# A change to a kernel

A Trainium2 kernel in Tile. Each change is traced through the code before it is run; then its result is given, and at the end why.

## The inputs

From the reference program:

~~~python
kernel_name = 'mk_gnn_resnorm_d2_gnn_r8_43d098'
~~~

The reference program's inputs, by name, type and shape:

~~~text
x: float32 [6250, 128]
src: int32 [100000]
dst: int32 [100000]
edge_attr_64: float32 [100000, 64]
edge_weight: float32 [100000]
L0_gnn_Wm: float32 [257, 128]
L0_gnn_bm: float32 [128]
L0_gnn_W1: float32 [256, 128]
L0_gnn_b1: float32 [128]
L0_gnn_W2: float32 [128, 128]
L0_gnn_b2: float32 [128]
L1_gnn_node_att_W: float32 [3, 128, 128]
L1_gnn_rel_att_W: float32 [3, 128, 128]
L1_gnn_rel_att_W1: float32 [3, 64, 128]
L1_gnn_rel_att_b1: float32 [3, 128]
L1_gnn_rel_att_W2: float32 [3, 128]
L1_gnn_rel_att_b2: float32 [3]
L1_gnn_node_fc_W: float32 [128, 128]
L1_gnn_node_fc_b: float32 [128]
L1_gnn_edge_fc_W: float32 [64, 64]
L1_gnn_edge_fc_b: float32 [64]
L1_gnn_out_fc_W: float32 [256, 128]
L1_gnn_out_fc_b: float32 [128]
L1_gnn_gate_W: float32 [128, 1]
L1_gnn_gate_b: float32 [1]
~~~

## The kernel

This version passes the check below. Parts that the changes do not touch are left out, as marked.

~~~python
import heapq
import math
from contextlib import ExitStack
import numpy as np
import concourse.bacc as bacc
import concourse.bass as bass
import concourse.tile as tile
from concourse import mybir
from concourse.bass_utils import run_bass_kernel_spmd
F32 = mybir.dt.float32
BF16 = mybir.dt.bfloat16
I32 = mybir.dt.int32
AF = mybir.ActivationFunctionType
ALU = mybir.AluOpType
AX = mybir.AxisListType
ET = mybir.EngineType
PSUM = bass.MemoryType.PSUM
DRAM = bass.MemoryType.DRAM
P = 128
W = 32
WS = 24
CH = 4
PADV = 1 << 20
NEG = -1.0e37
FAR = 1.0e27
BIG = 2.0**96
EPS = 1e-5
ds = bass.ds
class Dims:
    def __init__(self, n, e):
        self.N, self.E = n, e
        self.NT = -(-n // P)
        self.TR = -(-e // P)
        self.C = -(-self.TR // CH)
        self.G = -(-self.C // 4)
        self.TT = self.G * 16
        self.KT = -(-self.TT // P)
        self.done = [
            min(self.C, math.ceil((e * math.sqrt(min(1.0, P * (t + 1) / n)) + 1100) / 512))
            for t in range(self.NT - 1)
        ] + [self.C]
def body(tc, d, o, io):
    nc = tc.nc
    N, E, NT, TR, C, G, TT, KT = d.N, d.E, d.NT, d.TR, d.C, d.G, d.TT, d.KT
    NW = N + W
    ctx = ExitStack()
    with ctx:
        dram = ctx.enter_context(tc.tile_pool(name="dram", bufs=1, space=DRAM))
        big = ctx.enter_context(tc.tile_pool(name="big", bufs=1))
        cst = ctx.enter_context(tc.tile_pool(name="cst", bufs=1))
        w2 = ctx.enter_context(tc.tile_pool(name="w2", bufs=2))
        w1 = ctx.enter_context(tc.tile_pool(name="w1", bufs=1))
        sm = ctx.enter_context(tc.tile_pool(name="sm", bufs=4))
        pp = ctx.enter_context(tc.tile_pool(name="pp", bufs=1, space=PSUM))
        pool = {}
        l0x = ExitStack()
        l0 = l0x.enter_context(tc.tile_pool(name="l0", bufs=2))
        p0 = l0x.enter_context(tc.tile_pool(name="p0", bufs=1, space=PSUM))
        Pd = dram.tile([N, P], F32, name="Pd")
        Hd = dram.tile([N, P], F32, name="Hd")
        Bd = dram.tile([N, P], F32, name="Bd")
        Md = dram.tile([P * KT, P], BF16, name="Md")
        Ed = dram.tile([3, P * KT * P], BF16, name="Ed")
        Vd = dram.tile([P * KT, 6, P], BF16, name="Vd")
        T = big.tile([P, 5, NW], F32, name="T")
        hT = big.tile([P, NW], F32, name="hT")
        def load(name, shape, dt=F32, pool=None):
            t = (pool or cst).tile(shape, dt, name="c_" + name, bufs=1)
            nc.sync.dma_start(t, io[name])
            return t
        srcT = load("srcT", [P, TT], I32)
        xTs = {}
        Ws = load("Ws", [P, P], pool=l0)
        ident = load("ident", [P, P])
        U = big.tile([P, TT, 3], F32, name="U")
        Dmd = dram.tile([P, P * KT], BF16, name="Dmd")
        Ds = l0.tile([P, P * KT], BF16, name="Ds", bufs=1)
        gt = cst.tile([P, NT], F32, name="gt")
        for t in range(NT):
            n = min(P, N - t * P)
            xt = l0.tile([P, P], F32, tag="g", name="xt", bufs=10)
            nc.sync.dma_start(xt, io["xT"][:, t * P : (t + 1) * P])
            ps = p0.tile([P, P], F32, tag="t", name="psP", bufs=o["t0"])
            nc.tensor.matmul(ps[:n], xt[:, :n], Ws, start=True, stop=True)
            pr = l0.tile([P, P], F32, tag="g", name="pr", bufs=10)
            nc.vector.tensor_copy(pr[:n], ps[:n])
            nc.sync.dma_start(Pd[t * P : t * P + n], pr[:n])
        iot = load("iota", [P, W])
        ones = cst.tile([P, W], F32, name="ones")
        nc.vector.memset(ones, 1.0)
        ones3 = cst.tile([3, P], BF16, name="ones3")
        nc.vector.memset(ones3, 1.0)
        onesb = l0.tile([P, P], BF16, name="onesb", bufs=1)
        nc.vector.memset(onesb, 1.0)
        flat = T[:, 2:5, :].rearrange("p a b -> p (a b)")
        class Scratch:
            at = 0
            def tile(self, shape, dt, name=None, tag=None):
                k = math.prod(shape[1:])
                w = -(-k * (2 if dt == BF16 else 4) // 4)
                v = flat[: shape[0], self.at : self.at + w]
                self.at += w
                assert self.at <= 3 * NW
                if dt != F32:
                    v = v.bitcast(dt)[:, :k]
                if len(shape) == 3:
                    v = v.rearrange("p (a b) -> p a b", b=shape[2])
                if len(shape) == 4:
                    v = v.rearrange("p (a b c) -> p a b c", b=shape[2], c=shape[3])
                return v
        pro = Scratch()
        if True:
            dn = pro.tile([P, KT, P], I32, name="dn")
            nc.sync.dma_start(dn, io["dn"])
            dx = pro.tile([P, KT, P], I32, name="dx")
            nc.sync.dma_start(dx, io["dp"])
            D = pro.tile([P, KT, P], F32, name="D")
            X = pro.tile([P, KT, P], F32, name="X")
            Y = pro.tile([P, KT, P], BF16, name="Y")
            V = pro.tile([P, KT, 6, P], BF16, name="V")
            bn = pro.tile([P, KT], I32, name="bn")
# ... lines 122 to 127 left out
            dy = pro.tile([P, KT, P], I32, name="dy")
            nc.sync.dma_start(dy, io["dx"])
            nc.vector.tensor_tensor(X, dn, dy, op=ALU.not_equal)
            Z = pro.tile([P, KT, P], F32, name="Z")
# ... lines 132 to 134 left out
            Dm = pro.tile([P, P * KT], BF16, name="Dm")
            for a, b in ((D, Dm), (X, Ds)):
                for k in range(KT):
                    ps = p0.tile([P, P], F32, tag="t", name="psT", bufs=o["t0"])
# ... lines 139 to 148 left out
            ew = pro.tile([P, KT, P], F32, name="ew")
            nc.sync.dma_start(ew, io["ew"])
            for i in range(3):
                Y = pro.tile([P, KT, P], BF16, name="Y", tag="Y")
# ... lines 153 to 156 left out
            def split3(name, k, f):
                a = pro.tile([k, f], F32, name="s3a", tag="s3a")
                nc.sync.dma_start(a, io[name])
                out = []
                for i in range(3):
                    h = pro.tile([k, f], BF16, name=f"s3h{i}", tag=f"s3h{i}")
                    nc.vector.tensor_copy(h, a)
                    if i < 2:
                        nc.vector.tensor_tensor(a, a, h, op=ALU.subtract)
                    out.append(h)
                return out
            ww9 = l0.tile([9, P], BF16, name="ww9", bufs=1)
# ... lines 169 to 171 left out
            b2r = l0.tile([3, P], BF16, name="b2r", bufs=1)
            for j, h in enumerate(split3("b2", 1, P)):
                nc.sync.dma_start(b2r[j : j + 1], h)
            fbr = cst.tile([3, P + 1], BF16, name="fbr")
            for j, h in enumerate(split3("fgb", 1, P + 1)):
                nc.sync.dma_start(fbr[j : j + 1], h)
            Wd = load("Wd", [P, P], pool=l0)
            W1a = load("W1a", [P, P], pool=l0)
            W1b = load("W1b", [P, P], pool=l0)
            W2 = load("W2", [P, P], pool=l0)
            fgW = load("fgW", [P, P + 1])
            cols = load("cols", [P, 3])
            bm, b1, fcb = cols[:, 0:1], cols[:, 1:2], cols[:, 2:3]
            outb = cst.tile([P, P], F32, name="outb")
            nc.sync.dma_start(outb, io["outb"].to_broadcast([P, P]))
            Jf = pro.tile([24, P], F32, name="Jf")
            nc.sync.dma_start(Jf, io["J"])
            J = cst.tile([24, P], BF16, name="J")
            nc.vector.tensor_copy(J, Jf)
            PM = load("PM", [P, 2])
            Wf = cst.tile([P, 3, P], F32, name="Wf")
            w2p = cst.tile([P, 3, W], F32, name="w2p")
            nc.vector.memset(w2p, 0.0)
            b1f = cst.tile([P, 3], F32, name="b1f")
            nc.sync.dma_start(b1f, io["rb1"])
            efWT = pro.tile([64, P], F32, name="efWT")
            nc.sync.dma_start(efWT[:, 0:64], io["efWT"])
            nc.sync.dma_start(efWT[:, 64:128], io["efWT"])
            efb = pro.tile([64, 1], F32, name="efb")
            nc.sync.dma_start(efb, io["efb"])
            w2c = pro.tile([P, 3], F32, name="w2c")
            nc.sync.dma_start(w2c, io["rW2"])
            rw1 = pro.tile([64, 3, P], F32, name="rw1")
            nc.sync.dma_start(rw1, io["rW1"].rearrange("m i f -> i m f"))
            for m in range(3):
                nc.vector.tensor_copy(w2p[:, m, m : m + 1], w2c[:, m : m + 1])
                ps = p0.tile([P, P], F32, tag="t", name="psW", bufs=o["t0"])
                nc.tensor.matmul(ps, efWT, rw1[:, m, :], start=True, stop=True)
                nc.vector.tensor_copy(Wf[:, m, :], ps)
                ps = p0.tile([P, P], F32, tag="t", name="psW", bufs=o["t0"])
                nc.tensor.matmul(ps[:, 0:1], rw1[:, m, :], efb, start=True, stop=True)
                nc.vector.tensor_tensor(b1f[:, m : m + 1], b1f[:, m : m + 1], ps[:, 0:1], op=ALU.add)
            b2h = cst.tile([P, 1], F32, name="b2h")
            nc.vector.memset(b2h, 0.0)
            for q in range(4):
                nc.sync.dma_start(b2h[32 * q : 32 * q + 3], io["rb2"])
            nc.vector.tensor_scalar(b2h, b2h, 0.5, None, op0=ALU.mult)
            half = cst.tile([P, 1], F32, name="half")
            nc.vector.memset(half, 0.5)
            Wc = cst.tile([P, 4, P], F32, name="Wc")
            oW = pro.tile([P, 2, P], F32, name="oW")
            nc.sync.dma_start(oW, io["oW"].rearrange("(a i) f -> i a f", a=2))
            wt = pro.tile([P, 6, P], F32, name="wt")
# ... lines 225 to 228 left out
            for c in range(4):
                ps = p0.tile([P, P], F32, tag="t", name="psW", bufs=o["t0"])
                nc.tensor.matmul(ps, wt[:, 0 if c == 0 else c + 2], oW[:, 0 if c == 0 else 1], start=True, stop=True)
                nc.vector.tensor_scalar(Wc[:, c, :], ps, 1.0 / 3.0, None, op0=ALU.mult)
        nc.vector.memset(T, 0.0)
        nc.vector.memset(hT[:, N:NW], 0.0)
        def stats(x, n, g=0.25):
            s = sm.tile([P, 6], F32, name="bs")
            nc.vector.bn_stats(s[:n], x)
            yield 0.35
            mv = sm.tile([P, 2], F32, name="mv")
            nc.vector.bn_aggr(mv[:n], s[:n])
            yield g
            v = sm.tile([P, 1], F32, name="lv")
            nc.vector.tensor_scalar(v[:n], mv[:n, 1:2], EPS, None, op0=ALU.add)
            yield g
            y = sm.tile([P, 1], F32, name="ly")
            nc.vector.tensor_scalar(y[:n].bitcast(I32), v[:n].bitcast(I32), -0.5, float(0x5F3759DF), op0=ALU.mult, op1=ALU.add)
            yield g
            a = sm.tile([P, 1], F32, name="la")
            for _ in range(3):
                nc.vector.scalar_tensor_tensor(a[:n], y[:n], y[:n], v[:n], op0=ALU.mult, op1=ALU.mult)
                yield g
                nc.vector.tensor_scalar(a[:n], a[:n], -0.5, 1.5, op0=ALU.mult, op1=ALU.add)
                yield g
                nc.vector.tensor_tensor(y[:n], y[:n], a[:n], op=ALU.mult)
                yield g
            return mv, y
        def node1(t):
            n = min(P, N - t * P)
            s = slice(t * P, t * P + n)
            xt = l0.tile([P, P], F32, bufs=2, tag="xt", name="xt")
            nc.sync.dma_start(xt, io["xT"][:, t * P : (t + 1) * P])
            yield 3.0
            pn = p0.tile([P, 4, P], F32, tag="N", name="pn", bufs=2)
            nc.tensor.matmul(pn[:, 0, :n], Wd, xt[:, :n], start=True, stop=True)
            fl = l0.tile([P, P], F32, bufs=2, tag="fl", name="fl")
            nc.vector.tensor_copy(fl[:, :n], T[:, 0, s])
            yield 0.5
            ag = l0.tile([P, P], F32, bufs=1, tag="ag", name="ag")
# ... lines 269 to 276 left out
            hid = l0.tile([P, P], F32, bufs=1, tag="hid", name="hid")
# ... lines 278 to 284 left out
            x1 = l0.tile([P, P], F32, bufs=1, tag="x1", name="x1")
            nc.vector.tensor_scalar(x1[:n], pn[:n, 2, :], mv[:n, 0:1], y[:n], op0=ALU.subtract, op1=ALU.mult)
            yield 0.6
            pm = p0.tile([P, 4, P], F32, tag="N", name="pm", bufs=2)
# ... lines 289 to 291 left out
            xT1 = l0.tile([P, P], F32, bufs=1, tag="xT1", name="xT1")
# ... lines 293 to 298 left out
            hr = l0.tile([P, P], F32, bufs=1, tag="hr", name="hr")
            nc.scalar.activation(hr[:n], pm[:n, 2, :], AF.Copy)
            nc.sync.dma_start(Hd[s], hr[:n])
            g = sm.tile([P, 4], F32, name="g")
# ... lines 303 to 314 left out
            B1 = l0.tile([P, P], F32, bufs=1, tag="B1", name="B1")
# ... lines 316 to 321 left out
        def mlp():
            def loads(c):
                if c % 2 == 0 and c < 4 * G:
                    ef = w2.tile([P, 512], F32, tag="ef", name="ef")
                    nc.sync.dma_start(ef, io["ef"][:, (c // 2) * 512 : (c // 2 + 1) * 512])
                    efs[c // 2] = ef
            def step(c, m, psw, last):
                h, k = c % 2, c % 4
                ef = efs[c // 2]
                ps = pool["t"].tile([P, 512], F32, tag="t", name="pst", bufs=pool["tb"])
                nc.tensor.matmul(ps, Wf[64 * h : 64 * h + 64, m, :], ef[64 * h : 64 * h + 64, :], start=True, stop=True)
                yield 1.0
                tr = w2.tile([P, 512], F32, tag="tr", name="tr")
                nc.scalar.activation(tr, ps, AF.Relu, bias=b1f[:, m : m + 1])
                yield max(0.8, pool["pace"])
                for q in range(4):
                    nc.tensor.matmul(
                        psw[W * q : W * q + W, k, :], w2p[:, m, :], tr[:, q * P : (q + 1) * P],
                        start=(m == 0), stop=(m == 2), tile_position=(0, W * q), skip_group_check=True,
                    )
                if not last:
                    return
                yield 0.6
                ex = w1.tile([P, 4, P], F32, tag="ex", name="ex")
                nc.scalar.activation(ex, psw, AF.Tanh, bias=b2h, scale=0.5)
                yield 0.7
                nc.scalar.activation(ex, ex, AF.Exp, bias=half, scale=0.5)
                yield 0.9
                pu = pool["t"].tile([P, 4, 4, W], F32, tag="t", name="pu", bufs=pool["tb"])
                for i in range(4):
                    nc.tensor.transpose(pu[:, i], ex[:, i, :], ident)
                yield 0.7
                t0 = 4 * (c - 3)
                nc.vector.tensor_copy(U[:, t0 : t0 + 16, :].rearrange("e (s q) m -> e s q m", q=4), pu[:, :, :, 0:3])
                made[0] = c + 1
            efs = {}
            loads(0)
            for c in range(4 * G):
                if c % 4 == 0:
                    psw = pp.tile([P, 4, P], F32, tag="W", name="psw", bufs=1)
                for m in range(3):
                    if m == 1:
                        loads(c + 1)
                    plan.add(step(c, m, psw, m == 2 and c % 4 == 3), plan.now, True)
                    yield pool["pace"]
        def regs(bsl, t0, k, eng):
            return nc.values_load_multi_w_load_instructions(
                bsl[0:1, t0 % 16 : t0 % 16 + k], engines=[eng], min_val=0, max_val=N - 1,
                skip_runtime_bounds_check_because="node indices lie in range",
            )[1]
        def gathers(src, pl, bufs):
            for c in range(C):
                gs[c] = []
                for t in range(min(CH, TR - c * CH)):
                    g = pl.tile([P, P], F32, tag="g", name="g", bufs=bufs)
                    nc.gpsimd.indirect_dma_start(
                        out=g, out_offset=None, in_=src[:, :],
                        in_offset=bass.IndirectOffsetOnAxis(ap=srcT[:, c * CH + t : c * CH + t + 1], axis=0),
                    )
                    gs[c].append(g)
                yield PER
        def chunks0():
            def load(c):
                if c % 4 == 0:
                    bsl = l0.tile([1, 16], I32, tag="bsl", name="bsl")
                    nc.sync.dma_start(bsl, io["bF"][:, c * CH : c * CH + 16])
                    bsls[c // 4] = bsl
                es = l0.tile([9, 512], BF16, tag="es", name="es", bufs=2)
                for i in range(3):
                    nc.sync.dma_start(es[3 * i : 3 * i + 3], Ed[i : i + 1, c * 512 : c * 512 + 512].to_broadcast([3, 512]))
                ms = l0.tile([P, 512], BF16, tag="ms", name="ms", bufs=3)
                nc.sync.dma_start(ms, Md.rearrange("t e -> (t e)")[c * 512 : c * 512 + 512].unsqueeze(0).to_broadcast([P, 512]))
                return es, ms
            def one(c):
                nt = min(CH, TR - c * CH)
                f = nt * P
                es, ms = load(c)
                yield LEAD
                pa = p0.tile([P, 512], F32, tag="A", name="pa", bufs=1)
                nc.tensor.matmul(pa[:, :f], ww9, es[:, :f], start=True, stop=False)
                for t in range(nt):
                    nc.tensor.matmul(pa[:, t * P : (t + 1) * P], gs[c][t], ident, start=False, stop=(t == nt - 1), is_transpose=True)
                yield 1.0
                R = l0.tile([P, 512], F32, tag="R", name="R")
                nc.vector.tensor_tensor_scan(
                    R[:, :f], ms[:, :f], pa[:, :f], 0.0 if c == 0 else prev[0], op0=ALU.add, op1=ALU.max
                )
                prev[0] = R[:, f - 1 : f]
                yield 1.7
                pb = p0.tile([P, CH, P], F32, tag="B", name="pb", bufs=1)
                for t in range(nt):
                    nc.tensor.transpose(pb[:, t], R[:, t * P : (t + 1) * P], ident)
                yield 0.7
                RB = l0.tile([P, CH, P], F32, tag="RB", name="RB")
                nc.scalar.activation(RB[:, :nt], pb[:, :nt], AF.Copy)
                Sel = l0.tile([P, CH, WS], F32, tag="Sel", name="Sel")
                Selb = l0.tile([P, CH, WS], BF16, tag="Selb", name="Selb")
                for z in (Sel, Selb):
                    nc.vector.tensor_tensor(
                        z[:, :nt], iot[:, :WS].unsqueeze(1).to_broadcast([P, nt, WS]),
                        Ds[:, c * CH : c * CH + nt].unsqueeze(2).to_broadcast([P, nt, WS]), op=ALU.is_equal,
                    )
                    yield 0.3
                yield 0.9
                pc = p0.tile([P, CH, 2, WS], F32, tag="O", name="pc", bufs=1)
                nc.tensor.matmul(pc[:, :nt, 0, :], onesb, Selb[:, :nt], start=True, stop=True)
                for t in range(nt):
                    nc.tensor.matmul(pc[:, t, 1, :], RB[:, t], Sel[:, t], start=True, stop=True)
                yield 1.0
                bs = regs(bsls[c // 4], c * CH, nt, ET.DVE)
                for t in range(nt):
                    nc.vector.tensor_copy(T[:, 0:2, ds(bs[t], WS)], pc[:, t])
                    yield 0.35
                if True:
                    for t in range(NT):
                        if d.done[t] == c + 1:
                            last[0] = max(plan.now, last[0] + 2 * PER)
                            plan.add(node1(t), last[0])
            bsls, prev = {}, [None]
            for c in range(C):
                plan.add(one(c), plan.now)
                yield PER
        def node2(t):
            n = min(P, N - t * P)
            s = slice(t * P, t * P + n)
            B1 = l1.tile([P, P], F32, bufs=2, tag="xt", name="B1l")
            nc.sync.dma_start(B1[:n], Bd[s])
            st = l1.tile([P, 5, P], F32, bufs=1, tag="st", name="st")
            nc.vector.tensor_copy(st[:, :, :n], T[:, :, s])
            yield 1.0
            pz = p1.tile([P, 4, P], F32, tag="N", name="pz", bufs=1)
            nc.tensor.transpose(pz[:n, 0, :], st[:, 0, :n], ident)
            yield 0.5
            rz = sm.tile([P, 4], F32, name="rz")
            nc.vector.tensor_scalar(rz[:n], pz[:n, 0, :].rearrange("p (c j) -> p c j", c=4)[:, :, 0], 1e-30, None, op0=ALU.max)
            yield 0.3
            nc.vector.reciprocal(rz[:n], rz[:n])
            yield 0.3
            py = p1.tile([P, 4, P], F32, tag="N", name="py", bufs=1)
            for c in range(4):
                nc.tensor.matmul(py[:n, c, :], st[:, 1 + c, :n], Wc[:, c, :], start=True, stop=True)
            yield 1.3
            y = l1.tile([P, P], F32, bufs=1, tag="y", name="y")
            for c in range(4):
                nc.vector.scalar_tensor_tensor(y[:n], py[:n, c, :], rz[:n, c : c + 1], outb[:n] if c == 0 else y[:n], op0=ALU.mult, op1=ALU.add)
                yield 0.45
            nc.scalar.activation(y[:n], y[:n], AF.Relu, scale=gt[:n, t : t + 1])
# ... lines 469 to 472 left out
            m = sm.tile([P, 1], F32, name="nm")
            nc.vector.scalar_tensor_tensor(m[:n], mv[:n, 0:1], -1.0, r[:n], op0=ALU.mult, op1=ALU.mult)
            yield 0.5
            ov = l1.tile([P, P], F32, bufs=1, tag="ov", name="ov")
            nc.scalar.activation(ov[:n], y[:n], AF.Identity, bias=m[:n], scale=r[:n])
            yield 0.6
            nc.sync.dma_start(io["out"][s], ov[:n])
        def chunks1():
            Dm = l1.tile([P, P * KT], BF16, name="Dm", bufs=1)
            nc.sync.dma_start(Dm, Dmd)
            ERs = []
            for i in range(2):
                er = l1.tile([P, CH, WS + 2], F32, tag=f"ER{i}", name=f"ER{i}", bufs=1)
# ... lines 486 to 488 left out
            def load(c):
                if c % 4 == 0 and c < C:
                    vs = l1.tile([24, 4, P], BF16, tag="vs", name="vs")
                    nc.sync.dma_start(vs, Vd[c * CH : c * CH + 16].rearrange("(c t) r e -> (t r) c e", t=4))
                    bsl = l1.tile([P, 17], I32, tag="bsl", name="bsl")
                    nc.sync.dma_start(bsl, io["bF"][:, c * CH : c * CH + 17].to_broadcast([P, 17]))
                    cq = l1.tile([P, 17], F32, tag="cq", name="cq")
                    slabs[c // 4] = vs, bsl, cq
            def one(c):
                nt = min(CH, TR - c * CH)
                t0, q = c * CH, W * nt
                tq = t0 % 16
                if c == 0:
                    load(0)
                if c % 4 == 2:
                    load(c + 2)
                yield LEAD - 1.5
                vs, bsl, cq = slabs[c // 4]
                WH = l1.tile([P, CH, W], F32, tag="WH", name="WH")
                bs = regs(bsl, t0, nt + 1, ET.Activation)
                for t in range(nt):
                    nc.scalar.activation(WH[:, t, :], hT[:, ds(bs[t], W)], AF.Copy)
                    nc.scalar.activation(WH[:, t, W - 1 : W], hT[:, ds(bs[t + 1], 1)], AF.Copy)
                    yield 0.4
                yield 1.5 - 0.4 * nt
                ph = p1.tile([P, CH, P], F32, tag="A", name="ph", bufs=1)
                for t in range(nt):
                    nc.tensor.transpose(ph[:, t], gs[c][t], ident)
                yield 0.9
                HT = l1.tile([P, CH, P], F32, tag="HT", name="HT")
                nc.scalar.activation(HT[:, :nt], ph[:, :nt], AF.Copy)
                if c % 4 == 0:
                    nc.vector.tensor_tensor(cq[:, 1:17], bsl[:, 0:16], bsl[:, 1:17], op=ALU.not_equal)
                yield 0.5
                if c % 4 == 0:
                    nc.vector.tensor_scalar(cq[:, 1:17], cq[:, 1:17], FAR, None, op0=ALU.mult)
                yield 0.9
                ps = p1.tile([P, 3, P], F32, tag="B", name="ps", bufs=o["b"])
                for t in range(nt):
                    nc.tensor.matmul(
                        ps[W * t : W * t + W, 0], J[:, W * t : W * t + W], vs[:, c % 4, :],
                        start=True, stop=False, tile_position=(0, W * t), skip_group_check=True,
                    )
                for t in range(nt):
                    nc.tensor.matmul(
                        ps[W * t : W * t + W, 0], WH[:, t, :], HT[:, t],
                        start=False, stop=True, tile_position=(0, W * t), skip_group_check=True,
                    )
                yield 1.0
                nm = sm.tile([P, 2], F32, name="nmx")
                nc.vector.tensor_reduce(nm[:q, 0:1], ps[:q, 0], axis=AX.X, op=ALU.max)
                yield 0.35
                nc.vector.tensor_scalar(nm[:q, 1:2], nm[:q, 0:1], -1.0, FAR, op0=ALU.mult, op1=ALU.min)
                if c % 4 == 0:
                    if c == 0:
                        nc.vector.memset(cq[:, 0:1], FAR)
                    else:
                        nc.vector.tensor_copy(cq[:, 0:1], slabs[c // 4 - 1][2][:, 16:17])
                yield 0.6
                Pm = l1.tile([P, P], F32, tag="Pm", name="Pm")
                nc.scalar.activation(Pm[:q], ps[:q, 0], AF.Exp, bias=nm[:q, 1:2])
                nc.tensor.transpose(ps[:, 1, :q], nm[:q, 1:2].to_broadcast([q, P]), ident[:q, :q])
                yield 0.9
                nR = ps[:, 1, :q].rearrange("p (t j) -> p t j", j=W)
                nc.vector.tensor_tensor_scan(
                    cq[:, tq + 1 : tq + nt + 1], cq[:, tq + 1 : tq + nt + 1], nR[:, :, W - 1], cq[:, tq : tq + 1],
                    op0=ALU.add, op1=ALU.min,
                )
                yield 0.3
                DD = sm.tile([P, CH, 3], F32, name="DD")
                mn = sm.tile([P, CH], F32, name="mn")
                cp = cq[:, tq : tq + nt]
                nc.vector.tensor_tensor(mn[:, :nt], cp, nR[:, :, 0], op=ALU.min)
                nc.tensor.transpose(ps[:, 2, :q], Pm[:q], ident[:q, :q])
                yield 0.3
                nc.vector.tensor_tensor(DD[:, :nt, 1], mn[:, :nt], cp, op=ALU.subtract)
                nc.vector.tensor_tensor(DD[:, :nt, 2], mn[:, :nt], nR[:, :, 0], op=ALU.subtract)
                yield 0.25
                nc.vector.tensor_tensor(DD[:, :nt, 0], DD[:, :nt, 1], PM[:, 0:1].to_broadcast([P, nt]), op=ALU.mult)
                yield 0.5
                ER = ERs[c % 2]
                nc.scalar.activation(ER[:, :nt, 0:3], DD[:, :nt], AF.Exp)
                Mt = l1.tile([P, CH, WS], F32, tag="Mt", name="Mt", bufs=1)
                nc.vector.tensor_tensor(
                    Mt[:, :nt], iot[:, :WS].unsqueeze(1).to_broadcast([P, nt, WS]),
                    Dm[:, t0 : t0 + nt].unsqueeze(2).to_broadcast([P, nt, WS]), op=ALU.is_equal,
                )
                yield 0.7
                S = l1.tile([P, CH, 4, WS], F32, tag="S", name="S")
                nc.vector.tensor_tensor(
                    S[:, :nt, 0, :], ps[:, 2, :q].rearrange("p (t j) -> p t j", j=W)[:, :, 0:WS], ER[:, :nt, 2 : 2 + WS], op=ALU.mult
                )
                yield 0.2
                assert made[0] > c
                nc.vector.tensor_tensor(
                    S[:, :nt, 1:4, :], Mt[:, :nt].unsqueeze(2).to_broadcast([P, nt, 3, WS]),
                    U[:, t0 : t0 + nt, :].unsqueeze(3).to_broadcast([P, nt, 3, WS]), op=ALU.mult,
                )
                yield 0.9
                pos = []
                for h in range(0, nt, 2):
                    po = p1.tile([P, 2, 5, WS], F32, tag="O", name="po", bufs=2)
                    for k in range(4):
                        nc.tensor.matmul(
                            po[W * k : W * k + W, :, 0, :], ones[:, 0:W], S[:, h : h + 2, k, :], start=True, stop=True,
                            tile_position=(0, W * k), skip_group_check=True,
                        )
                    for t in (h, h + 1):
                        nc.tensor.matmul(
                            po[:, t - h, 1:5, :].rearrange("p c j -> p (c j)"), gs[c][t], S[:, t].rearrange("p c j -> p (c j)"),
                            start=True, stop=True, skip_group_check=True,
                        )
                    pos.append(po)
                    yield 0.6
                yield 0.4
                bs = regs(bsl, t0, nt, ET.DVE)
                for t in range(nt):
                    a = T[:, 0:2, ds(bs[t], 1)]
                    nc.vector.tensor_tensor(a, a, ER[:, t, 0:2].unsqueeze(2), op=ALU.mult)
                    yield 0.25
                    a = T[:, :, ds(bs[t], WS)]
                    nc.vector.tensor_tensor(a, a, pos[t // 2][:, t % 2], op=ALU.add)
                    yield 0.25
                for t in range(NT):
                    if d.done[t] == c + 1:
                        last[0] = max(plan.now, last[0] + 2 * PER)
                        plan.add(node2(t), last[0])
            for c in range(C):
                plan.add(one(c), plan.now)
                yield PER
        PER, LEAD = o["per"], 8.0
        plan = Plan()
        last = [0.0]
        gs = {}
        mg = mlp()
        pool.update(t=p0, tb=o["t0"], pace=PER / (3 * o["m0"]))
        with tc.manual_schedule():
            plan.add(gathers(Pd, l0, 10), -9.0)
            plan.add(chunks0(), -LEAD)
            plan.add(mg, -1.0, True)
            plan.run(mg)
        l0x.close()
        l1 = ctx.enter_context(tc.tile_pool(name="l1", bufs=2))
        p1 = ctx.enter_context(tc.tile_pool(name="p1", bufs=1, space=PSUM))
        pool.update(t=p1, tb=1, pace=PER / (3 * o["m1"]))
        gs.clear()
        with tc.manual_schedule():
            t = plan.now
            plan.add(gathers(Hd, l1, 18), t)
            plan.add(chunks1(), t + 1.0)
            plan.add(mg, t, True)
            plan.run()
class Plan:
    def __init__(self):
        self.heap, self.seq, self.now = [], 0, -1e9
    def add(self, gen, at, fill=False):
        self.seq += 1
        heapq.heappush(self.heap, (at, self.seq, gen, fill))
    def step(self):
        at, _, gen, fill = heapq.heappop(self.heap)
        self.now = max(self.now, at)
        dt = next(gen, None)
        if dt is not None:
            self.add(gen, at + dt, fill)
    def run(self, keep=None):
        while any(not x[3] for x in self.heap):
            self.step()
        self.heap = [x for x in self.heap if x[2] is not keep]
        heapq.heapify(self.heap)
        while self.heap:
            self.step()
OPT = dict(m0=0.55, m1=0.47, per=4.15, t0=2, b=2)
def layout(a):
# ... lines 662 to 665 left out
    tn = P * d.KT
    def pad(v, k, c):
        r = np.full((k, *v.shape[1:]), c, v.dtype)
        r[: len(v)] = v
        return r
# ... lines 671 to 688 left out
    PM = np.zeros((P, 2), f)
    PM[:W, 0] = 1.0
    ef = pad(a["edge_attr_64"], d.G * 2048, 0).reshape(d.G * 2, 2, 512, 64).transpose(1, 3, 0, 2).reshape(P, -1)
    io = dict(
# ... lines 693 to 701 left out
        ef=ef,
# ... lines 703 to 707 left out
        outb=a["L1_gnn_out_fc_b"][None],
        J=Jb.astype(f), PM=PM,
# ... lines 710 to 714 left out
        ident=np.eye(P, dtype=f), iota=np.tile(np.arange(W, dtype=f), (P, 1)),
    )
    return d, {k: np.ascontiguousarray(v) for k, v in io.items()}
def kernel(**inputs):
    d, arrays = layout(inputs)
    nc = bacc.Bacc("TRN2", target_bir_lowering=False, num_devices=1)
    io = {k: nc.dram_tensor(k, list(v.shape), mybir.dt.from_np(v.dtype), kind="ExternalInput").ap() for k, v in arrays.items()}
    io["out"] = nc.dram_tensor("out", [d.N, P], F32, kind="ExternalOutput").ap()
    with tile.TileContext(nc) as tc:
        body(tc, d, OPT, io)
    r = run_bass_kernel_spmd(nc, [arrays], core_ids=[0])
    return r.results[0]["out"]
~~~

## The check

Each version is built for the chip and then run in the instruction-level simulator with its race detector on. The run must end, and the outputs must be finite and agree with the reference within bounds. A version can fail by a data race, a semaphore race, a deadlock, NaN or inf, wrong values, a read of memory that it has not written, or a refusal by the build. The simulator fills memory that was never written with NaN and refuses most reads of bytes that still belong to an earlier tile. Tile gives a tile its slot at its first write; tiles of one tag take their slots in the order in which the code first writes them, while other ready work may be reordered; a deadlock over slots is found when the kernel is built.

## Change 1, to the kernel above

~~~diff
--- before.py
+++ after.py
@@ -68,11 +68,30 @@
             t = (pool or cst).tile(shape, dt, name="c_" + name, bufs=1)
             nc.sync.dma_start(t, io[name])
             return t
+        flat = T[:, 2:5, :].rearrange("p a b -> p (a b)")
+        class Scratch:
+            at = 0
+            def tile(self, shape, dt, name=None, tag=None):
+                k = math.prod(shape[1:])
+                w = -(-k * (2 if dt == BF16 else 4) // 4)
+                v = flat[: shape[0], self.at : self.at + w]
+                self.at += w
+                assert self.at <= 3 * NW
+                if dt != F32:
+                    v = v.bitcast(dt)[:, :k]
+                if len(shape) == 3:
+                    v = v.rearrange("p (a b) -> p a b", b=shape[2])
+                if len(shape) == 4:
+                    v = v.rearrange("p (a b c) -> p a b c", b=shape[2], c=shape[3])
+                return v
+        pro = Scratch()
         srcT = load("srcT", [P, TT], I32)
         xTs = {}
-        Ws = load("Ws", [P, P], pool=l0)
+        Ws = pro.tile([P, P], F32)
+        nc.sync.dma_start(Ws, io["Ws"])
         ident = load("ident", [P, P])
         U = big.tile([P, TT, 3], F32, name="U")
+        Wcd = dram.tile([P, 4, P], F32, name="Wcd")
         Dmd = dram.tile([P, P * KT], BF16, name="Dmd")
         Ds = l0.tile([P, P * KT], BF16, name="Ds", bufs=1)
         gt = cst.tile([P, NT], F32, name="gt")
@@ -92,23 +111,6 @@
         nc.vector.memset(ones3, 1.0)
         onesb = l0.tile([P, P], BF16, name="onesb", bufs=1)
         nc.vector.memset(onesb, 1.0)
-        flat = T[:, 2:5, :].rearrange("p a b -> p (a b)")
-        class Scratch:
-            at = 0
-            def tile(self, shape, dt, name=None, tag=None):
-                k = math.prod(shape[1:])
-                w = -(-k * (2 if dt == BF16 else 4) // 4)
-                v = flat[: shape[0], self.at : self.at + w]
-                self.at += w
-                assert self.at <= 3 * NW
-                if dt != F32:
-                    v = v.bitcast(dt)[:, :k]
-                if len(shape) == 3:
-                    v = v.rearrange("p (a b) -> p a b", b=shape[2])
-                if len(shape) == 4:
-                    v = v.rearrange("p (a b c) -> p a b c", b=shape[2], c=shape[3])
-                return v
-        pro = Scratch()
         if True:
             dn = pro.tile([P, KT, P], I32, name="dn")
             nc.sync.dma_start(dn, io["dn"])
@@ -182,14 +184,13 @@
             fgW = load("fgW", [P, P + 1])
             cols = load("cols", [P, 3])
             bm, b1, fcb = cols[:, 0:1], cols[:, 1:2], cols[:, 2:3]
-            outb = cst.tile([P, P], F32, name="outb")
-            nc.sync.dma_start(outb, io["outb"].to_broadcast([P, P]))
             Jf = pro.tile([24, P], F32, name="Jf")
             nc.sync.dma_start(Jf, io["J"])
             J = cst.tile([24, P], BF16, name="J")
             nc.vector.tensor_copy(J, Jf)
             PM = load("PM", [P, 2])
-            Wf = cst.tile([P, 3, P], F32, name="Wf")
+            Wf = cst.tile([P, 2, 3, P], F32, name="Wf")
+            nc.vector.memset(Wf, 0.0)
             w2p = cst.tile([P, 3, W], F32, name="w2p")
             nc.vector.memset(w2p, 0.0)
             b1f = cst.tile([P, 3], F32, name="b1f")
@@ -207,7 +208,8 @@
                 nc.vector.tensor_copy(w2p[:, m, m : m + 1], w2c[:, m : m + 1])
                 ps = p0.tile([P, P], F32, tag="t", name="psW", bufs=o["t0"])
                 nc.tensor.matmul(ps, efWT, rw1[:, m, :], start=True, stop=True)
-                nc.vector.tensor_copy(Wf[:, m, :], ps)
+                for h in range(2):
+                    nc.vector.tensor_copy(Wf[64 * h : 64 * h + 64, h, m, :], ps[64 * h : 64 * h + 64])
                 ps = p0.tile([P, P], F32, tag="t", name="psW", bufs=o["t0"])
                 nc.tensor.matmul(ps[:, 0:1], rw1[:, m, :], efb, start=True, stop=True)
                 nc.vector.tensor_tensor(b1f[:, m : m + 1], b1f[:, m : m + 1], ps[:, 0:1], op=ALU.add)
@@ -218,7 +220,7 @@
             nc.vector.tensor_scalar(b2h, b2h, 0.5, None, op0=ALU.mult)
             half = cst.tile([P, 1], F32, name="half")
             nc.vector.memset(half, 0.5)
-            Wc = cst.tile([P, 4, P], F32, name="Wc")
+            Wc = pro.tile([P, 4, P], F32, name="Wc")
             oW = pro.tile([P, 2, P], F32, name="oW")
             nc.sync.dma_start(oW, io["oW"].rearrange("(a i) f -> i a f", a=2))
             wt = pro.tile([P, 6, P], F32, name="wt")
@@ -230,6 +232,7 @@
                 ps = p0.tile([P, P], F32, tag="t", name="psW", bufs=o["t0"])
                 nc.tensor.matmul(ps, wt[:, 0 if c == 0 else c + 2], oW[:, 0 if c == 0 else 1], start=True, stop=True)
                 nc.vector.tensor_scalar(Wc[:, c, :], ps, 1.0 / 3.0, None, op0=ALU.mult)
+            nc.sync.dma_start(Wcd, Wc)
         nc.vector.memset(T, 0.0)
         nc.vector.memset(hT[:, N:NW], 0.0)
         def stats(x, n, g=0.25):
@@ -329,8 +332,8 @@
                 h, k = c % 2, c % 4
                 ef = efs[c // 2]
                 ps = pool["t"].tile([P, 512], F32, tag="t", name="pst", bufs=pool["tb"])
-                nc.tensor.matmul(ps, Wf[64 * h : 64 * h + 64, m, :], ef[64 * h : 64 * h + 64, :], start=True, stop=True)
-                yield 1.0
+                nc.tensor.matmul(ps, Wf[:, h, m, :], ef, start=True, stop=True)
+                yield 1.3
                 tr = w2.tile([P, 512], F32, tag="tr", name="tr")
                 nc.scalar.activation(tr, ps, AF.Relu, bias=b1f[:, m : m + 1])
                 yield max(0.8, pool["pace"])
@@ -401,17 +404,17 @@
                 nc.tensor.matmul(pa[:, :f], ww9, es[:, :f], start=True, stop=False)
                 for t in range(nt):
                     nc.tensor.matmul(pa[:, t * P : (t + 1) * P], gs[c][t], ident, start=False, stop=(t == nt - 1), is_transpose=True)
-                yield 1.0
+                yield 1.2
                 R = l0.tile([P, 512], F32, tag="R", name="R")
                 nc.vector.tensor_tensor_scan(
                     R[:, :f], ms[:, :f], pa[:, :f], 0.0 if c == 0 else prev[0], op0=ALU.add, op1=ALU.max
                 )
                 prev[0] = R[:, f - 1 : f]
-                yield 1.7
+                yield 2.0
                 pb = p0.tile([P, CH, P], F32, tag="B", name="pb", bufs=1)
                 for t in range(nt):
                     nc.tensor.transpose(pb[:, t], R[:, t * P : (t + 1) * P], ident)
-                yield 0.7
+                yield 1.0
                 RB = l0.tile([P, CH, P], F32, tag="RB", name="RB")
                 nc.scalar.activation(RB[:, :nt], pb[:, :nt], AF.Copy)
                 Sel = l0.tile([P, CH, WS], F32, tag="Sel", name="Sel")
@@ -422,7 +425,7 @@
                         Ds[:, c * CH : c * CH + nt].unsqueeze(2).to_broadcast([P, nt, WS]), op=ALU.is_equal,
                     )
                     yield 0.3
-                yield 0.9
+                yield 1.0
                 pc = p0.tile([P, CH, 2, WS], F32, tag="O", name="pc", bufs=1)
                 nc.tensor.matmul(pc[:, :nt, 0, :], onesb, Selb[:, :nt], start=True, stop=True)
                 for t in range(nt):
@@ -449,7 +452,7 @@
             st = l1.tile([P, 5, P], F32, bufs=1, tag="st", name="st")
             nc.vector.tensor_copy(st[:, :, :n], T[:, :, s])
             yield 1.0
-            pz = p1.tile([P, 4, P], F32, tag="N", name="pz", bufs=1)
+            pz = p1.tile([P, 4, P], F32, tag="t", name="pz", bufs=2)
             nc.tensor.transpose(pz[:n, 0, :], st[:, 0, :n], ident)
             yield 0.5
             rz = sm.tile([P, 4], F32, name="rz")
@@ -457,7 +460,8 @@
             yield 0.3
             nc.vector.reciprocal(rz[:n], rz[:n])
             yield 0.3
-            py = p1.tile([P, 4, P], F32, tag="N", name="py", bufs=1)
+            outb, Wc = late["outb"], late["Wc"]
+            py = p1.tile([P, 4, P], F32, tag="t", name="py", bufs=2)
             for c in range(4):
                 nc.tensor.matmul(py[:n, c, :], st[:, 1 + c, :n], Wc[:, c, :], start=True, stop=True)
             yield 1.3
@@ -480,6 +484,11 @@
         def chunks1():
             Dm = l1.tile([P, P * KT], BF16, name="Dm", bufs=1)
             nc.sync.dma_start(Dm, Dmd)
+            outb = l1.tile([P, P], F32, name="outb", bufs=1)
+            nc.sync.dma_start(outb, io["outb"].to_broadcast([P, P]))
+            Wc = l1.tile([P, 4, P], F32, name="Wc", bufs=1)
+            nc.sync.dma_start(Wc, Wcd)
+            late.update(outb=outb, Wc=Wc)
             ERs = []
             for i in range(2):
                 er = l1.tile([P, CH, WS + 2], F32, tag=f"ER{i}", name=f"ER{i}", bufs=1)
@@ -490,9 +499,9 @@
                 if c % 4 == 0 and c < C:
                     vs = l1.tile([24, 4, P], BF16, tag="vs", name="vs")
                     nc.sync.dma_start(vs, Vd[c * CH : c * CH + 16].rearrange("(c t) r e -> (t r) c e", t=4))
-                    bsl = l1.tile([P, 17], I32, tag="bsl", name="bsl")
+                    bsl = l1.tile([P, 17], I32, tag="bsl", name="bsl", bufs=3)
                     nc.sync.dma_start(bsl, io["bF"][:, c * CH : c * CH + 17].to_broadcast([P, 17]))
-                    cq = l1.tile([P, 17], F32, tag="cq", name="cq")
+                    cq = l1.tile([P, 17], F32, tag="cq", name="cq", bufs=3)
                     slabs[c // 4] = vs, bsl, cq
             def one(c):
                 nt = min(CH, TR - c * CH)
@@ -502,70 +511,72 @@
                     load(0)
                 if c % 4 == 2:
                     load(c + 2)
-                yield LEAD - 1.5
+                yield LEAD - 2.0
                 vs, bsl, cq = slabs[c // 4]
                 WH = l1.tile([P, CH, W], F32, tag="WH", name="WH")
                 bs = regs(bsl, t0, nt + 1, ET.Activation)
                 for t in range(nt):
-                    nc.scalar.activation(WH[:, t, :], hT[:, ds(bs[t], W)], AF.Copy)
+                    nc.scalar.activation(WH[:, t, 0 : W - 1], hT[:, ds(bs[t], W - 1)], AF.Copy)
                     nc.scalar.activation(WH[:, t, W - 1 : W], hT[:, ds(bs[t + 1], 1)], AF.Copy)
                     yield 0.4
-                yield 1.5 - 0.4 * nt
+                yield 2.0 - 0.4 * nt
                 ph = p1.tile([P, CH, P], F32, tag="A", name="ph", bufs=1)
                 for t in range(nt):
                     nc.tensor.transpose(ph[:, t], gs[c][t], ident)
-                yield 0.9
-                HT = l1.tile([P, CH, P], F32, tag="HT", name="HT")
+                yield 1.2
+                HT = l1.tile([P, CH, P], F32, tag="HT", name="HT", bufs=1)
                 nc.scalar.activation(HT[:, :nt], ph[:, :nt], AF.Copy)
                 if c % 4 == 0:
                     nc.vector.tensor_tensor(cq[:, 1:17], bsl[:, 0:16], bsl[:, 1:17], op=ALU.not_equal)
-                yield 0.5
+                yield 0.8
                 if c % 4 == 0:
                     nc.vector.tensor_scalar(cq[:, 1:17], cq[:, 1:17], FAR, None, op0=ALU.mult)
-                yield 0.9
-                ps = p1.tile([P, 3, P], F32, tag="B", name="ps", bufs=o["b"])
+                yield 0.8
+                ps = p1.tile([P, P], F32, tag="X", name="ps", bufs=1)
                 for t in range(nt):
                     nc.tensor.matmul(
-                        ps[W * t : W * t + W, 0], J[:, W * t : W * t + W], vs[:, c % 4, :],
+                        ps[W * t : W * t + W], J[:, W * t : W * t + W], vs[:, c % 4, :],
                         start=True, stop=False, tile_position=(0, W * t), skip_group_check=True,
                     )
                 for t in range(nt):
                     nc.tensor.matmul(
-                        ps[W * t : W * t + W, 0], WH[:, t, :], HT[:, t],
+                        ps[W * t : W * t + W], WH[:, t, :], HT[:, t],
                         start=False, stop=True, tile_position=(0, W * t), skip_group_check=True,
                     )
-                yield 1.0
+                yield 1.2
                 nm = sm.tile([P, 2], F32, name="nmx")
-                nc.vector.tensor_reduce(nm[:q, 0:1], ps[:q, 0], axis=AX.X, op=ALU.max)
-                yield 0.35
+                nc.vector.tensor_reduce(nm[:q, 0:1], ps[:q], axis=AX.X, op=ALU.max)
+                yield 0.4
                 nc.vector.tensor_scalar(nm[:q, 1:2], nm[:q, 0:1], -1.0, FAR, op0=ALU.mult, op1=ALU.min)
                 if c % 4 == 0:
                     if c == 0:
                         nc.vector.memset(cq[:, 0:1], FAR)
                     else:
                         nc.vector.tensor_copy(cq[:, 0:1], slabs[c // 4 - 1][2][:, 16:17])
-                yield 0.6
+                yield 0.8
                 Pm = l1.tile([P, P], F32, tag="Pm", name="Pm")
-                nc.scalar.activation(Pm[:q], ps[:q, 0], AF.Exp, bias=nm[:q, 1:2])
-                nc.tensor.transpose(ps[:, 1, :q], nm[:q, 1:2].to_broadcast([q, P]), ident[:q, :q])
-                yield 0.9
-                nR = ps[:, 1, :q].rearrange("p (t j) -> p t j", j=W)
+                nc.scalar.activation(Pm[:q], ps[:q], AF.Exp, bias=nm[:q, 1:2])
+                pr = p1.tile([P, P], F32, tag="Y", name="pr", bufs=1)
+                nc.tensor.transpose(pr[:, :q], nm[:q, 1:2].to_broadcast([q, P]), ident[:q, :q])
+                yield 1.0
+                nr = sm.tile([P, CH, 2], F32, name="nr")
+                nc.vector.tensor_copy(nr[:, :nt, 0:2], pr[:, :q].rearrange("p (t j) -> p t j", j=W)[:, :, 0 : W : W - 1])
+                yield 0.2
                 nc.vector.tensor_tensor_scan(
-                    cq[:, tq + 1 : tq + nt + 1], cq[:, tq + 1 : tq + nt + 1], nR[:, :, W - 1], cq[:, tq : tq + 1],
+                    cq[:, tq + 1 : tq + nt + 1], cq[:, tq + 1 : tq + nt + 1], nr[:, :nt, 1], cq[:, tq : tq + 1],
                     op0=ALU.add, op1=ALU.min,
                 )
-                yield 0.3
+                yield 0.25
                 DD = sm.tile([P, CH, 3], F32, name="DD")
                 mn = sm.tile([P, CH], F32, name="mn")
                 cp = cq[:, tq : tq + nt]
-                nc.vector.tensor_tensor(mn[:, :nt], cp, nR[:, :, 0], op=ALU.min)
-                nc.tensor.transpose(ps[:, 2, :q], Pm[:q], ident[:q, :q])
-                yield 0.3
+                nc.vector.tensor_tensor(mn[:, :nt], cp, nr[:, :nt, 0], op=ALU.min)
+                yield 0.25
                 nc.vector.tensor_tensor(DD[:, :nt, 1], mn[:, :nt], cp, op=ALU.subtract)
-                nc.vector.tensor_tensor(DD[:, :nt, 2], mn[:, :nt], nR[:, :, 0], op=ALU.subtract)
+                nc.vector.tensor_tensor(DD[:, :nt, 2], mn[:, :nt], nr[:, :nt, 0], op=ALU.subtract)
                 yield 0.25
                 nc.vector.tensor_tensor(DD[:, :nt, 0], DD[:, :nt, 1], PM[:, 0:1].to_broadcast([P, nt]), op=ALU.mult)
-                yield 0.5
+                yield 0.8
                 ER = ERs[c % 2]
                 nc.scalar.activation(ER[:, :nt, 0:3], DD[:, :nt], AF.Exp)
                 Mt = l1.tile([P, CH, WS], F32, tag="Mt", name="Mt", bufs=1)
@@ -573,18 +584,21 @@
                     Mt[:, :nt], iot[:, :WS].unsqueeze(1).to_broadcast([P, nt, WS]),
                     Dm[:, t0 : t0 + nt].unsqueeze(2).to_broadcast([P, nt, WS]), op=ALU.is_equal,
                 )
-                yield 0.7
+                yield 0.1
+                pt = p1.tile([P, P], F32, tag="Y", name="pt", bufs=1)
+                nc.tensor.transpose(pt[:, :q], Pm[:q], ident[:q, :q])
+                yield 0.4
                 S = l1.tile([P, CH, 4, WS], F32, tag="S", name="S")
-                nc.vector.tensor_tensor(
-                    S[:, :nt, 0, :], ps[:, 2, :q].rearrange("p (t j) -> p t j", j=W)[:, :, 0:WS], ER[:, :nt, 2 : 2 + WS], op=ALU.mult
-                )
-                yield 0.2
                 assert made[0] > c
                 nc.vector.tensor_tensor(
                     S[:, :nt, 1:4, :], Mt[:, :nt].unsqueeze(2).to_broadcast([P, nt, 3, WS]),
                     U[:, t0 : t0 + nt, :].unsqueeze(3).to_broadcast([P, nt, 3, WS]), op=ALU.mult,
                 )
-                yield 0.9
+                yield 0.5
+                nc.vector.tensor_tensor(
+                    S[:, :nt, 0, :], pt[:, :q].rearrange("p (t j) -> p t j", j=W)[:, :, 0:WS], ER[:, :nt, 2 : 2 + WS], op=ALU.mult
+                )
+                yield 1.0
                 pos = []
                 for h in range(0, nt, 2):
                     po = p1.tile([P, 2, 5, WS], F32, tag="O", name="po", bufs=2)
@@ -599,16 +613,15 @@
                             start=True, stop=True, skip_group_check=True,
                         )
                     pos.append(po)
-                    yield 0.6
-                yield 0.4
+                    yield 0.7
                 bs = regs(bsl, t0, nt, ET.DVE)
                 for t in range(nt):
                     a = T[:, 0:2, ds(bs[t], 1)]
                     nc.vector.tensor_tensor(a, a, ER[:, t, 0:2].unsqueeze(2), op=ALU.mult)
-                    yield 0.25
+                    yield 0.3
                     a = T[:, :, ds(bs[t], WS)]
                     nc.vector.tensor_tensor(a, a, pos[t // 2][:, t % 2], op=ALU.add)
-                    yield 0.25
+                    yield 0.3
                 for t in range(NT):
                     if d.done[t] == c + 1:
                         last[0] = max(plan.now, last[0] + 2 * PER)
@@ -619,7 +632,7 @@
         PER, LEAD = o["per"], 8.0
         plan = Plan()
         last = [0.0]
-        gs = {}
+        gs, late = {}, {}
         mg = mlp()
         pool.update(t=p0, tb=o["t0"], pace=PER / (3 * o["m0"]))
         with tc.manual_schedule():
@@ -630,11 +643,11 @@
         l0x.close()
         l1 = ctx.enter_context(tc.tile_pool(name="l1", bufs=2))
         p1 = ctx.enter_context(tc.tile_pool(name="p1", bufs=1, space=PSUM))
-        pool.update(t=p1, tb=1, pace=PER / (3 * o["m1"]))
+        pool.update(t=p1, tb=2, pace=PER / (3 * o["m1"]))
         gs.clear()
         with tc.manual_schedule():
             t = plan.now
-            plan.add(gathers(Hd, l1, 18), t)
+            plan.add(gathers(Hd, l1, 20), t)
             plan.add(chunks1(), t + 1.0)
             plan.add(mg, t, True)
             plan.run()
~~~

### Trace

1. Hunks in order.
 - `Scratch` and `pro` move up, and `Ws` becomes a `pro` slice of `T[:, 2:5]`. DRAM tile `Wcd` is added.
 - `outb` leaves `cst`. `Wf` becomes `[P, 2, 3, P]`, zeroed, with two half copies. `Wc` becomes scratch, stored to `Wcd`.
 - The mlp matmul uses K = 128. Delays change in `chunks0`.
 - `pz` and `py` move from tag "N" to tag "t" with `bufs=2`. `outb` and `Wc` come from `late`.
 - `chunks1` loads `outb` and `Wc`, and `bsl` and `cq` get three slots. `WH` is copied as 31 + 1 columns, and `HT` gets one slot.
 - `ps` goes to tag "X", the two other transposes to tag "Y" (`pr`, `pt`). New tile `nr` holds two columns per tile. The S products swap order.
 - `tb=2` in layer 1, and 20 gather slots.

2. `Ws`: the DMA `nc.sync.dma_start(Ws, io["Ws"])` writes `flat[:, 0:128]`, and the first-loop matmuls read it. `dn` now begins at word 128, so nothing written during the loop overlaps. `nc.vector.memset(T, 0.0)` comes after all readers in code, and Tile tracks T's write-after-read. The scratch total grows by 128 + 512 words against `3 * NW`; some scratch lines are unprinted, and that sum is not formed here.

3. `Wc`: four `tensor_scalar` write all of `Wc[:, 0..3, :]`, then `nc.sync.dma_start(Wcd, Wc)`, then the memset of T. The DMA reads before the memset by a tracked dependency. `chunks1` reads `Wcd` into an `l1` tile, a tracked DRAM read after write. Who fills `late` before node2? `late.update(outb=outb, Wc=Wc)` runs in the first step of `chunks1`, before any `plan.add(node2(t), ...)`. `late` is bound before `plan.run`. Both names become locals of `node2`, assigned before `py` and the `y` loop use them.

4. `Wf`: `efWT` holds the same 64 columns twice, so `ps` rows 0–63 and 64–127 both hold the product. h=0 copies rows 0–63 to `Wf[0:64, 0, m]`, h=1 rows 64–127 to `Wf[64:128, 1, m]`; the rest is zero by the memset. The matmul with all of `ef` therefore adds 0 times the other half. Could that half be NaN? `ef` is written whole by its DMA, and its tail is padded with 0 in `layout`. The value equals the old K = 64 product. Source and destination partitions agree.

5. PSUM in layer 1. Before: W 1, t 1, N 1, A 1, B 2, O 2 = 8 banks. After: W 1, t 2, A 1, X 1, Y 1, O 2 = 8. `pst` and `pz` are 2 KiB, one bank each; `po` is 2·5·24·4 = 960 B. It fits exactly, and the Trainium skill gives eight 2 KiB banks per partition.

6. Slot lives in `one(c)`, measured from its start with PER 4.15. `ph` 8.0 to `HT` 9.2. `HT` (one slot) 9.2 to 10.8, next at 13.35. `ps` 10.8 to `Pm` at 13.2, next 14.95. `pr` 13.2 to 14.2. `pt` 16.05 to the S product at 16.95, and the next `pr` is at 17.35. So Y alternates pr, pt, pr in emission order with every reader emitted before the next write. `po` 17.95 and 18.65, the last add near 21.45, the next `po` 22.1. No cycle in these tags.

7. `nr`: `[:, :, 0 : W : W - 1]` with W=32 names indices 0 and 31, two elements, filling `nr[:, :nt, 0:2]`. Column 1 replaces `nR[:, :, W - 1]` in the scan, column 0 replaces `nR[:, :, 0]` in `mn` and `DD`. Every use is remapped. The copy reads one PSUM operand on VectorE and writes fp32 SBUF. The S product has one PSUM input, `pt`, and one SBUF input, `ER`; the Trainium skill allows VectorE at most one tensor input from PSUM.

8. Is S complete? `S[:, :nt, 1:4]` and then `S[:, :nt, 0]` are both written before the `po` matmuls. `ER[c % 2]` is written at 15.95 and read until 21.15, with the next use of that buffer at 24.25. Its other columns are set in left-out lines, which stay as they were.

9. `WH`: columns 0..30 from `hT[:, bs..bs+30]`, column 31 from `hT[:, bs[t+1]]`. The old copy of column 31 was overwritten anyway. All 32 columns are written, and index N−1+30 lies below NW. The value is the same.

10. `cq` and `bsl`: slab 0 is last used by `regs(bsl, ...)` of c=3 at 12.45 + 19.35 = 31.8. `load(8)` comes at c=6, 24.9, and takes the third slot. `load(12)` at 41.5 then finds slab 0 released. c=4 reads `slabs[0][2][:, 16:17]` at 16.6 + 12.4 = 29.0; the scan of c=3 wrote it at 12.45 + 14.4 = 26.85. `vs`, still two slots, is last read at 23.25 against a reload at 24.9.

11. Tag "t" now serves `pst`, `pu`, `pz` and `py`. The pace in layer 1 is 4.15/1.41 = 2.943. `pst` lives 1.3, `pu` starts 6.44 after its step and lives 0.7, `pz` lives 0.5, `py` about 2.65. Can three overlap? Yes: a `pst` at 5.89 is live when `pu` is written at 6.44, and a node2 tile may fall there. Is that a cycle? The third write waits on PE for a relu (ACT) or a DVE read emitted slightly later. A cycle needs the reader, or an instruction ahead of it on its own queue, to wait, directly or through other queues, on the third write or on PE work emitted after it.

12. On ACT the only candidates are `HT`, 1.2 after `ph`, and tanh, 0.6 after the psw matmuls. For `HT` the third write and `ph` must both fall within 0.1 of `pst`. A third write from `pu` comes 0.557 after its neighbouring `pst`, too late. For node2, starts differ from chunk ends by multiples of PER: modulo 4.15, `pz` is at 2.0, `py` at 3.1, `ph` at 3.85, so that window is missed. Tanh comes at 4.84 of its step, while relus fall at 4.24 and 7.19, so it does not intervene. On DVE, `pu`'s copy is 0.7 after its write; `nr` needs 1.0, the S product 0.9, the first add 1.0 after the last `po`. A `pz` written inside those 0.7 only adds its own read 0.5 later, and `pz` itself needs the third slot, whose holder frees from `pst`'s relu on ACT. No closed cycle is found.

13. `assert made[0] > c`: the check moves from about 15.4 to 16.45 after a chunk's start, while the mlp path lengthens by 0.3. The margin grows. Layer 0 also gets slightly longer, so more mlp steps run there.

14. Gathers: tile g lives from t + 4.15c to the second `po` at t + 1 + 18.65 = 19.65; 20 slots cover five chunks, 20.75. Layer 0: `pa` 8.0 to 9.2, `R` 9.2 to the next scan at 13.35, `pb` 11.2 to 12.2, `pc` 13.8 to about 16, next 17.95. Two `R` slots suffice. `ms` spans 9.2 against three slots, 12.45.

15. SBUF: layer 1 moves `outb` and `Wc` across pools, adds 1536 B for `Wf`, 1024 B of gathers, 192 B of `bsl` and `cq` and 128 B of `nr`, and frees 2048 B of `HT`. Growth is below 1 KiB, and the total is not formed here.

16. Nothing fails on the printed lines. The riskiest new access is the node2 use of tag "t" beside the mlp tiles; two slots and readers on separate queues close it. The unformed scratch and SBUF sums leave a small chance of a refusal. The forecast is a pass.

Verdict before the run: it passes the check (chance of passing: 82 in 100).

### Result

The version passed the check.

## Why change 1 passed

A near version deadlocked:

~~~text
DeadlockException: Deadlock detected!
Tile bsl_23889 (needed by I-23890, InstDMACopy from kernel.py::503) is waiting for a slot of tag 'bsl' (without tag= or offset=, a tile's tag is its name) of pool 'l1' (bufs=2); all of that tag's slots are held by bsl_22913, bsl_23399.
Tile g_24257 (needed by I-24260, InstDMACopy from kernel.py::380) is waiting for a slot of tag 'g' (without tag= or offset=, a tile's tag is its name) of pool 'l1' (bufs=20); all of that tag's slots are held by g_23607, g_23611, g_23615, g_23619, g_23734, g_23738, g_23742, g_23746, g_23849, g_23853, g_23857, g_23861, g_23989, g_23993, g_23997, g_24001, g_24120, g_24124, g_24128, g_24132.
[cut]
~~~

From that version to this one:

~~~diff
--- before.py
+++ after.py
@@ -500,7 +500,7 @@
                     vs = l1.tile([24, 4, P], BF16, tag="vs", name="vs")
                     nc.sync.dma_start(vs, Vd[c * CH : c * CH + 16].rearrange("(c t) r e -> (t r) c e", t=4))
-                    bsl = l1.tile([P, 17], I32, tag="bsl", name="bsl")
+                    bsl = l1.tile([P, 17], I32, tag="bsl", name="bsl", bufs=3)
                     nc.sync.dma_start(bsl, io["bF"][:, c * CH : c * CH + 17].to_broadcast([P, 17]))
-                    cq = l1.tile([P, 17], F32, tag="cq", name="cq")
+                    cq = l1.tile([P, 17], F32, tag="cq", name="cq", bufs=3)
                     slabs[c // 4] = vs, bsl, cq
             def one(c):
~~~

The tightest place is the slab of register offsets. `load(c + 2)` issues its `bsl` DMA at `c % 4 == 2`. For slab 2 that is c=6, 24.9 on the chunk clock. Slab 0 is last read by `regs(bsl, t0, nt, ET.DVE)` of c=3, at 12.45 + 19.35 = 31.8. With two slots the DMA waits on a read placed later in the plan; `bufs=3` gives it a free slot. Slab 3's DMA, at 41.5, follows 31.8.

The near version differs only in the slots of `bsl` and `cq`, and its message names `bsl` waiting on two held slots. The full gather ring fits stalled chunks. The message is cut and does not print the whole cycle. Likely, node2's `B1` DMA sits behind the waiting `bsl` DMA on the sync queue, the VectorE work needing it stalls ahead of the `regs` load, and the chunk holding `bsl` cannot finish.

The earlier kernel also had two slots and the same inversion: its last read was at 12.45 + 17.9 = 30.35, a wait of 5.45. That wait fitted; the longer delays make it 6.9. That a new tile waits while all slots of its tag are held comes from the message; that a slot frees only after its tile's accesses is how Tile releases a tile, which the message does not print.

On a chip. No chip run of this version is shown, and a pass in the simulator leaves that open.

The trace in hindsight. The forecast was right. Step 10 decided it: 31.8 against 24.9, the third slot, and slab 0 free by 41.5 all recount. Step 10 did not follow what a waiting `bsl` DMA would hold up on the sync queue, and step 16 named tag "t" as the riskiest access where the near run points to `bsl`. The pass settles the sums that steps 2 and 15 left unformed, and the tag "t" doubt of steps 11 and 12. Step 8 rested on left-out lines for the other `ER` columns; step 2 on left-out scratch lines.

To carry over. When delays in a planned software pipeline grow, recompute for each prefetched tile the distance from the reload to the last read of the slot it reuses, and check what queues behind a reload that must wait.
